# A change to a kernel

A Trainium2 kernel in raw Bass for eight cores. Each change is traced through the code before it is run; then its result is given, and at the end why.

## The kernel

This version passes the check below.

~~~python
import math
from contextlib import ExitStack
import concourse.bass as bass
from concourse import mybir
P = 128
ALU = mybir.AluOpType
ACT = mybir.ActivationFunctionType
F32 = mybir.dt.float32
F32R = mybir.dt.float32r
BF16 = mybir.dt.bfloat16
I32 = mybir.dt.int32
CORES = 8
THD = 2.5
GRAD_ORDER_MIN = 4
EPS = 1e-5
QGROUP = 32
GU_RAW_SLOTS = 7
THIRD_RAW_SLOTS = 6
GU_SLOTS = 3
DOWN_SLOTS = 4
H_SLOTS = 3
GU_BANKS = 4
DOWN_LAG = 2
BRANCH_STEP = 2
WARM_COLUMNS = 512
WARM_START, WARM_STATS, WARM_SCALE, WARM_NORM, WARM_TURN = 7, 2, 2, 1, 3
def block_kernel(nc, x, first, pairs, branch, thirds, q_w, q_scales, q_zeros, bias, out):
    T, H = x.shape
    TILES = T // P
    K = H // P
    GUW = 2 * H
    POINT, DISCOUNT = GUW, GUW + 1
    RAW_W = branch.shape[1]
    POWERS = RAW_W - DISCOUNT + 1
    PAIRS = pairs.shape[0] + first.shape[0] // 2 + 1
    STEPS = thirds.shape[0]
    FFN_CHUNKS = STEPS - 1
    LAST_CHUNK = FFN_CHUNKS - 1
    assert H == 512 and TILES == 2 and POWERS == 1 + 2 * (PAIRS - STEPS)
    def chunk_of(s):
        return None if s == BRANCH_STEP else s - (s > BRANCH_STEP)
    def step_of(f):
        return f + (f >= BRANCH_STEP)
    with ExitStack() as ctx:
        def sb(name, shape, dt):
            return ctx.enter_context(nc.sbuf_tensor(name, shape, dt))
        def bank(name):
            return ctx.enter_context(nc.psum_tensor(name, [P, 512], F32))
        def sem(name):
            return ctx.enter_context(nc.semaphore(name))
        X = sb("X", [P, TILES, H], F32)
        x_bias = sb("x_bias", [P, TILES, H], F32)
        xhat = sb("xhat", [P, TILES, H], F32)
        xT_hi = sb("xT_hi", [P, K, T], F32R)
        xT_lo = sb("xT_lo", [P, K, T], F32R)
        gu_raw = sb("gu_raw", [P, GU_RAW_SLOTS, RAW_W], F32)
        third_raw = sb("third_raw", [P, THIRD_RAW_SLOTS, H], F32)
        gu_w = sb("gu_w", [P, GU_SLOTS, 2, GUW], F32R)
        down_w = sb("down_w", [P, DOWN_SLOTS, 2, H], F32R)
        fuse_w = sb("fuse_w", [P, 2, POWERS, H], F32R)
        q_val = sb("q_val", [P, K, H], F32)
        q_zero = sb("q_zero", [P, H], F32)
        q_scale = sb("q_scale", [P, H], F32)
        q_split = sb("q_split", [P, 2, K, H], F32R)
        silu_gate = sb("silu_gate", [P, 2, T], F32)
        h = sb("h", [P, 2, T], F32)
        hT = sb("hT", [P, H_SLOTS, 2, T], F32R)
        power = sb("power", [P, POWERS, T], F32)
        kept = sb("kept", [P, T], F32)
        delta = sb("delta", [P, T], F32)
        abs_delta = sb("abs_delta", [P, T], F32)
        rT = sb("rT", [P, POWERS, 2, T], F32R)
        out_sb = sb("out_sb", [P, TILES, H], F32)
        bias_sb = sb("bias_sb", [P, H], F32)
        ident = sb("ident", [P, P], F32)
        warm = sb("warm", [P, P], BF16)
        x1_sum = sb("x1_sum", [P, TILES], F32)
        x1_mean = sb("x1_mean", [P, TILES], F32)
        bn = sb("bn", [P, 2 * TILES, 6], F32)
        mean_var = sb("mean_var", [P, 2 * TILES, 2], F32)
        var_eps = sb("var_eps", [P, 2 * TILES], F32)
        rstd = sb("rstd", [P, 2 * TILES], F32)
        minus_half = sb("minus_half", [P, 1], F32)
        lp = sb("lp", [P, 1], F32)
        minus_disc = sb("minus_disc", [P, POWERS - 1], F32)
        e_base = sb("e_base", [P, POWERS - 1], F32)
        coef = sb("coef", [P, POWERS - 1], F32)
        sum_bank = [bank(f"sum_bank{i}") for i in range(TILES)]
        turn_bank = [bank(f"turn_bank{i}") for i in range(TILES)]
        gu_bank = [bank(f"gu_bank{i}") for i in range(GU_BANKS)]
        FIRST = [(0, 0, K // 2, turn_bank[0]), (0, K // 2, K // 2, gu_bank[2]), (1, 0, K, turn_bank[1])]
        SECOND = [(0, 0, K, turn_bank[0]), (1, 0, K // 2, turn_bank[1]), (1, K // 2, K // 2, gu_bank[-1])]
        x_loaded = [sem(f"x_loaded{i}") for i in range(TILES)]
        point_copied = sem("point_copied")
        silu_set = sem("silu_set")
        bias_loaded = sem("bias_loaded")
        half_loaded = [sem(f"half_loaded{i}") for i in range(2)]
        gu_loaded = [sem(f"gu_loaded{i}") for i in range(GU_RAW_SLOTS)]
        third_loaded = [sem(f"third_loaded{i}") for i in range(THIRD_RAW_SLOTS)]
        q_loaded = sem("q_loaded")
        const_set = sem("const_set")
        warm_set = sem("warm_set")
        ident_ready = sem("ident_ready")
        bn_ready = sem("bn_ready")
        mean_ready = sem("mean_ready")
        var_eps_ready = sem("var_eps_ready")
        rstd_ready = sem("rstd_ready")
        xhat_ready = [sem(f"xhat_ready{n}") for n in range(2)]
        turned = [sem(f"turned{n}") for n in range(2)]
        xT_hi_ready = [[sem(f"xT_hi_ready{n}{p}") for p in range(len(turns))]
                       for n, turns in enumerate((FIRST, SECOND))]
        xT_lo_ready = [sem(f"xT_lo_ready{n}") for n in range(2)]
        minus_disc_ready = sem("minus_disc_ready")
        coef_ready = sem("coef_ready")
        gu_hi = sem("gu_hi")
        first_gu_lo = sem("first_gu_lo")
        gu_lo = sem("gu_lo")
        third_hi = sem("third_hi")
        third_lo = sem("third_lo")
        gu_done = sem("gu_done")
        silu_done = sem("silu_done")
        first_tile_done = sem("first_tile_done")
        first_silu_done = sem("first_silu_done")
        first_h_ready = sem("first_h_ready")
        first_h_turned = sem("first_h_turned")
        h_ready = sem("h_ready")
        h_hi = sem("h_hi")
        h_lo = sem("h_lo")
        down_done = sem("down_done")
        delta_ready = sem("delta_ready")
        abs_ready = sem("abs_ready")
        up_copied = sem("up_copied")
        power_ready = sem("power_ready")
        r_hi = sem("r_hi")
        r_lo = sem("r_lo")
        q_sub = sem("q_sub")
        q_mul = sem("q_mul")
        q_hi = sem("q_hi")
        q_lo = sem("q_lo")
        sum_done = sem("sum_done")
        x1_ready = sem("x1_ready")
        x1_mean_ready = sem("x1_mean_ready")
        bias_added = sem("bias_added")
        linear_done = sem("linear_done")
        out_ready = sem("out_ready")
        stored = sem("stored")
        def gu_hi_count(s, half=1):
            return 2 * s + half + 1 if s < 2 else s + 3
        def gu_lo_count(s, half=1):
            return half + 1 if s < 2 else s + 1
        first_bank = [gu_bank[0], sum_bank[1]]
        def power_count(m):
            return m if m <= GRAD_ORDER_MIN else m + 1
        def parts_with(i, k):
            return [p for p, (tile, k0, ks, _) in enumerate(SECOND) if tile == i and k0 <= k < k0 + ks]
        def token_tile(i):
            return slice(i * P, (i + 1) * P)
        Q_STEP = 10
        Q_HALF = K // 2
        POWERS_AT = {BRANCH_STEP + m: [m] for m in range(1, POWERS)}
        SPLITS_AT = {BRANCH_STEP + m + 2: [m] for m in range(POWERS)}
        HALF = H // 2
        OUT_PARTS = [(0, 0, H), (1, 0, HALF), (1, HALF, HALF)]
        block = ctx.enter_context(nc.Block())
        @block.sync
        def _(sp):
            def load_gu(i):
                slot = i % GU_RAW_SLOTS
                if i >= GU_RAW_SLOTS:
                    if i == GU_RAW_SLOTS:
                        sp.wait_ge(first_gu_lo, 2)
                    else:
                        sp.wait_ge(gu_lo, gu_lo_count(i - GU_RAW_SLOTS))
                    if i - GU_RAW_SLOTS == BRANCH_STEP:
                        sp.wait_ge(point_copied, 1)
                        sp.wait_ge(minus_disc_ready, 1)
                if i == BRANCH_STEP:
                    sp.dma_start(gu_raw[:, slot, :], branch[:, :]).then_inc(gu_loaded[slot], 16)
                else:
                    sp.dma_start(gu_raw[:, slot, 0:GUW], pairs[i - 2 - (i > BRANCH_STEP), :, :]) \
                        .then_inc(gu_loaded[slot], 16)
            def load_third(i):
                slot = i % THIRD_RAW_SLOTS
                if i >= THIRD_RAW_SLOTS:
                    sp.wait_ge(third_lo, i - THIRD_RAW_SLOTS + 1)
                sp.dma_start(third_raw[:, slot, :], thirds[i, :, :]).then_inc(third_loaded[slot], 16)
            def load_q():
                sp.dma_start(q_val[:, :, :].rearrange("p k n -> p (k n)").bitcast(I32), q_w[:, :]) \
                    .then_inc(q_loaded, 16)
                for dst, src in ((q_zero, q_zeros), (q_scale, q_scales)):
                    groups = src.shape[0]
                    sp.dma_start(dst[:, :], src.unsqueeze(1).to_broadcast([groups, P // groups, H])) \
                        .then_inc(q_loaded, 16)
            for i in range(TILES):
                sp.dma_start(X[:, i, :], x[i * P:(i + 1) * P, :]).then_inc(x_loaded[i], 16)
            for i in range(2):
                sp.dma_start(gu_raw[:, i, 0:H], first[2 * i, :, :]).then_inc(half_loaded[i], 16)
                sp.dma_start(gu_raw[:, i, H:GUW], first[2 * i + 1, :, :]).then_inc(gu_loaded[i], 16)
            for i in range(2, PAIRS):
                load_gu(i)
                if 0 <= i - 2 < STEPS:
                    load_third(i - 2)
            load_q()
            sp.dma_start(bias_sb[:, :], bias.unsqueeze(0).to_broadcast([P, H])).then_inc(bias_loaded, 16)
            for n, (i, c, w) in enumerate(OUT_PARTS):
                sp.wait_ge(out_ready, n + 1)
                sp.dma_start(out[i * P:(i + 1) * P, c:c + w], out_sb[:, i, c:c + w]).then_inc(stored, 16)
            sp.wait_ge(stored, 16 * len(OUT_PARTS))
        @block.gpsimd
        def _(pool):
            pool.memset(ident[:, :], 0.0).then_inc(const_set, 1)
            pool.memset(minus_half[:, :], -0.5).then_inc(const_set, 1)
            pool.memset(e_base[:, :], math.e).then_inc(const_set, 1)
            pool.wait_ge(const_set, 3)
            pool.affine_select(out=ident[:, :], in_=ident[:, :], compare_op=ALU.not_equal, fill=1.0,
                               base=0, pattern=[[-1, P]], channel_multiplier=1).then_inc(ident_ready, 1)
            def inv_std(n):
                pool.wait_ge(var_eps_ready, n + 1)
                pool.tensor_tensor(rstd[:, n:n + 1], var_eps[:, n:n + 1], minus_half[:, :], ALU.pow) \
                    .then_inc(rstd_ready, 1)
            for i in range(TILES):
                inv_std(i)
            pool.wait_ge(gu_loaded[BRANCH_STEP], 16)
            pool.tensor_copy(lp[:, :], gu_raw[:, BRANCH_STEP, POINT:DISCOUNT]).then_inc(point_copied, 1)
            pool.tensor_scalar(minus_disc[:, :], gu_raw[:, BRANCH_STEP, DISCOUNT:RAW_W], -1.0, None, ALU.mult) \
                .then_inc(minus_disc_ready, 1)
            pool.wait_ge(minus_disc_ready, 1)
            pool.tensor_tensor(coef[:, :], e_base[:, :], minus_disc[:, :], ALU.pow).then_inc(coef_ready, 1)
            pool.wait_ge(bias_loaded, 16)
            for i in range(TILES):
                inv_std(TILES + i)
                pool.wait_ge(x1_ready, i + 1)
                pool.tensor_tensor(x_bias[:, i, :], X[:, i, :], bias_sb[:, :], ALU.add) \
                    .then_inc(bias_added, 1)
        @block.scalar
        def _(act):
            def split_turned(n, p):
                i, k, ks, bank = (FIRST, SECOND)[n][p]
                act.wait_ge(turned[n], p + 1)
                act.activation(xT_hi[:, k:k + ks, token_tile(i)],
                               bank[:, 0:ks * P].rearrange("p (k n) -> p k n", k=ks), ACT.Copy) \
                    .then_inc(xT_hi_ready[n][p], 1)
            def half_gu_hi(i, half):
                act.wait_ge((half_loaded, gu_loaded)[half][i], 16)
                cols = slice(half * H, (half + 1) * H)
                act.activation(gu_w[:, i, 0, cols], gu_raw[:, i, cols], ACT.Copy).then_inc(gu_hi, 1)
            def split_gu(i):
                act.wait_ge(gu_loaded[i % GU_RAW_SLOTS], 16 * (i // GU_RAW_SLOTS + 1))
                if i < STEPS:
                    if i >= GU_SLOTS:
                        act.wait_ge(gu_done, i - GU_SLOTS + 1)
                    dst = gu_w[:, i % GU_SLOTS, 0, :]
                else:
                    m = 1 + 2 * (i - STEPS)
                    dst = fuse_w[:, 0, m:m + 2, :].rearrange("p m n -> p (m n)")
                act.activation(dst, gu_raw[:, i % GU_RAW_SLOTS, 0:GUW], ACT.Copy).then_inc(gu_hi, 1)
            def split_third(s):
                act.wait_ge(third_loaded[s % THIRD_RAW_SLOTS], 16 * (s // THIRD_RAW_SLOTS + 1))
                if s == BRANCH_STEP:
                    dst = fuse_w[:, 0, 0, :]
                else:
                    f = chunk_of(s)
                    dst = down_w[:, f % DOWN_SLOTS, 0, :]
                    if f >= DOWN_SLOTS:
                        act.wait_ge(down_done, f - DOWN_SLOTS + 1)
                act.activation(dst, third_raw[:, s % THIRD_RAW_SLOTS, :], ACT.Copy).then_inc(third_hi, 1)
            def first_silu():
                act.wait_ge(first_tile_done, 1)
                act.activation(silu_gate[:, 0, token_tile(0)], first_bank[0][:, 0:P], ACT.Silu) \
                    .then_inc(first_silu_done, 1)
                act.wait_ge(gu_done, 1)
                act.activation(silu_gate[:, 0, token_tile(1)], first_bank[1][:, 0:P], ACT.Silu) \
                    .then_inc(silu_done, 1)
            def silu(s):
                f = chunk_of(s)
                act.wait_ge(gu_done, s + 1)
                if f >= 2:
                    act.wait_ge(h_ready, f - 1)
                act.activation(silu_gate[:, f % 2, :], gu_bank[s % GU_BANKS][:, 0:T], ACT.Silu) \
                    .then_inc(silu_done, 1)
            def split_h(f):
                if f == 0:
                    act.wait_ge(first_h_turned, 1)
                    src = turn_bank[0][:, 0:T]
                else:
                    act.wait_ge(h_ready, f + 1)
                    src = h[:, f % 2, :]
                if f >= H_SLOTS:
                    act.wait_ge(down_done, f - H_SLOTS + 1)
                act.activation(hT[:, f % H_SLOTS, 0, :], src, ACT.Copy).then_inc(h_hi, 1)
            def split_power(m):
                if m == 0:
                    act.wait_ge(up_copied, 1)
                    act.activation(rT[:, 0, 0, :], power[:, 0, :], ACT.Copy).then_inc(r_hi, 1)
                else:
                    act.wait_ge(power_ready, power_count(m))
                    if m == 1:
                        act.wait_ge(coef_ready, 1)
                    act.activation(rT[:, m, 0, :], power[:, m, :], ACT.Copy, scale=coef[:, m - 1:m]) \
                        .then_inc(r_hi, 1)
            def split_q(half):
                act.wait_ge(q_mul, half + 1)
                ks = slice(half * Q_HALF, (half + 1) * Q_HALF)
                act.activation(q_split[:, 0, ks, :], q_val[:, ks, :], ACT.Copy).then_inc(q_hi, 1)
            act.wait_ge(warm_set, 1)
            act.activation(silu_gate[:, 0, 0:1], warm[:, 0:1], ACT.Silu).then_inc(silu_set, 1)
            split_turned(0, 0)
            half_gu_hi(0, 0)
            split_turned(0, 1)
            split_turned(0, 2)
            half_gu_hi(0, 1)
            for half in range(2):
                half_gu_hi(1, half)
            first_silu()
            for s in range(STEPS + 1):
                before = s - 1
                for m in SPLITS_AT.get(s, []):
                    split_power(m)
                if before == BRANCH_STEP:
                    act.wait_ge(delta_ready, 1)
                    act.activation(power[:, 0, :], gu_bank[BRANCH_STEP % GU_BANKS][:, 0:T], ACT.Copy) \
                        .then_inc(up_copied, 1)
                    act.activation(abs_delta[:, :], delta[:, :], ACT.Abs).then_inc(abs_ready, 1)
                elif before > 0:
                    silu(before)
                if before >= 0:
                    split_third(before)
                if before >= 0 and before != BRANCH_STEP:
                    split_h(chunk_of(before))
                if s + 2 < PAIRS:
                    split_gu(s + 2)
            for half in range(2):
                split_q(half)
            for p in range(len(SECOND)):
                split_turned(1, p)
        @block.tensor
        def _(pe):
            def product(ps, pairs, first, last):
                for j, (a, b) in enumerate(pairs):
                    mm = pe.matmul(ps, a, b, start=(first and j == 0), stop=(last and j == len(pairs) - 1))
                return mm
            def turn(n, p):
                i, k0, ks, bank = (FIRST, SECOND)[n][p]
                pe.wait_ge(xhat_ready[n], p + 1)
                for k in range(ks):
                    mm = pe.transpose(bank[:, k * P:(k + 1) * P], xhat[:, i, (k0 + k) * P:(k0 + k + 1) * P],
                                      ident[:, :])
                mm.then_inc(turned[n], 1)
            def warm_up(n, columns=WARM_COLUMNS):
                times = columns // P
                for _ in range(n):
                    pe.matmul(gu_bank[1][:, 0:columns].rearrange("p (j n) -> p j n", j=times), warm[:, :],
                              warm[:, :].unsqueeze(1).to_broadcast([P, times, P]), start=True, stop=True)
            def half_term(s, half, part, xT, first, last):
                for k in range(K):
                    col = half * H + k * P
                    mm = pe.matmul(gu_bank[s % GU_BANKS][:, half * T:(half + 1) * T], gu_w[:, s % GU_SLOTS, part, col:col + P], xT[:, k, :],
                                   start=(first and k == 0), stop=(last and k == K - 1))
                return mm
            def first_turns():
                pe.wait_ge(x_loaded[0], 16)
                warm_up(WARM_STATS)
                pe.wait_ge(mean_ready, 1)
                warm_up(WARM_SCALE)
                pe.wait_ge(rstd_ready, 1)
                warm_up(WARM_NORM)
                turn(0, 0)
                turn(0, 1)
                warm_up(WARM_TURN, WARM_COLUMNS // 2)
                turn(0, 2)
            def first_term(i, ks, part, xT, first=False, last=False):
                for k in ks:
                    mm = pe.matmul(first_bank[i][:, 0:2 * P], xT[:, k, token_tile(i)],
                                   gu_w[:, 0, part, 2 * k * P:2 * (k + 1) * P],
                                   start=(first and k == ks[0]), stop=(last and k == ks[-1]))
                return mm
            def first_gate_up():
                near, far = range(K // 2), range(K // 2, K)
                pe.wait_ge(xT_hi_ready[0][0], 1)
                pe.wait_ge(gu_hi, 1)
                first_term(0, near, 0, xT_hi, first=True)
                pe.wait_ge(xT_lo_ready[0], 1)
                first_term(0, near, 0, xT_lo)
                pe.wait_ge(first_gu_lo, 1)
                first_term(0, near, 1, xT_hi)
                pe.wait_ge(xT_hi_ready[0][2], 1)
                first_term(1, near, 0, xT_hi, first=True)
                first_term(1, near, 1, xT_hi)
                pe.wait_ge(xT_hi_ready[0][1], 1)
                pe.wait_ge(gu_hi, 2)
                first_term(0, far, 0, xT_hi)
                first_term(1, far, 0, xT_hi)
                pe.wait_ge(xT_lo_ready[0], 3)
                first_term(0, far, 0, xT_lo)
                first_term(1, near, 0, xT_lo)
                pe.wait_ge(first_gu_lo, 2)
                first_term(0, far, 1, xT_hi, last=True).then_inc(first_tile_done, 1)
                first_term(1, far, 0, xT_lo)
                first_term(1, far, 1, xT_hi, last=True).then_inc(gu_done, 1)
            def turn_first_h():
                pe.wait_ge(first_h_ready, 1)
                pe.wait_ge(h_ready, 1)
                for i in range(TILES):
                    mm = pe.transpose(turn_bank[0][:, token_tile(i)], h[:, 0, token_tile(i)], ident[:, :])
                mm.then_inc(first_h_turned, 1)
            def gate_up(s):
                if s >= GU_BANKS:
                    last_use = s - GU_BANKS
                    if last_use == BRANCH_STEP:
                        pe.wait_ge(up_copied, 1)
                        pe.wait_ge(delta_ready, 1)
                    else:
                        pe.wait_ge(h_ready, chunk_of(last_use) + 1)
                for half in range(2):
                    if half == 0 or s == 1:
                        pe.wait_ge(gu_hi, gu_hi_count(s, half))
                    half_term(s, half, 0, xT_hi, True, False)
                    half_term(s, half, 0, xT_lo, False, False)
                    if half == 0 or s == 1:
                        pe.wait_ge(gu_lo, gu_lo_count(s, half))
                    mm = half_term(s, half, 1, xT_hi, False, True)
                mm.then_inc(gu_done, 1)
            def into_sum(i, a_hi, a_lo, w_hi, w_lo, first, last):
                return product(sum_bank[i][:, :], [(a_hi, w_hi), (a_hi, w_lo), (a_lo, w_hi)], first, last)
            def down(f, i, last):
                if i == 0:
                    pe.wait_ge(h_lo, f + 1)
                    pe.wait_ge(third_lo, step_of(f) + 1)
                return into_sum(i, hT[:, f % H_SLOTS, 0, token_tile(i)], hT[:, f % H_SLOTS, 1, token_tile(i)],
                                down_w[:, f % DOWN_SLOTS, 0, :], down_w[:, f % DOWN_SLOTS, 1, :],
                                f == 0, last)
            def fuse(m, i):
                if i == 0:
                    pe.wait_ge(r_lo, m + 1)
                    if m == 0:
                        pe.wait_ge(third_lo, BRANCH_STEP + 1)
                    else:
                        pe.wait_ge(gu_lo, gu_lo_count(STEPS + (m - 1) // 2))
                into_sum(i, rT[:, m, 0, token_tile(i)], rT[:, m, 1, token_tile(i)],
                         fuse_w[:, 0, m, :], fuse_w[:, 1, m, :], False, False)
            def linear(n, hook=None):
                i, c, w = OUT_PARTS[n]
                for t, (xT, part) in enumerate([(xT_hi, 0), (xT_hi, 1), (xT_lo, 0)]):
                    if t == 0 and n == 0:
                        pe.wait_ge(q_hi, 2)
                    if t == 1 and n == 0:
                        pe.wait_ge(q_lo, 2)
                    for k in range(K):
                        for p in parts_with(i, k):
                            if t == 0:
                                pe.wait_ge(xT_hi_ready[1][p], 1)
                            if t == 2:
                                pe.wait_ge(xT_lo_ready[1], p + 1)
                        mm = pe.matmul(gu_bank[n][:, 0:w], xT[:, k, token_tile(i)], q_split[:, part, k, c:c + w],
                                       start=(t == 0 and k == 0), stop=(t == 2 and k == K - 1))
                        if hook is not None:
                            hook(t * K + k)
                mm.then_inc(linear_done, 1)
            pe.wait_ge(warm_set, 1)
            warm_up(WARM_START)
            pe.wait_ge(ident_ready, 1)
            first_turns()
            first_gate_up()
            gate_up(1)
            turn_first_h()
            for s in range(2, STEPS + DOWN_LAG):
                if s < STEPS:
                    gate_up(s)
                f = chunk_of(s - DOWN_LAG)
                if f is not None and f != LAST_CHUNK:
                    for i in range(TILES):
                        mm = down(f, i, False)
                    mm.then_inc(down_done, 1)
            for i in range(TILES):
                for m in range(POWERS):
                    fuse(m, i)
                    if i == 1 and m == 4:
                        turn(1, 0)
                down(LAST_CHUNK, i, True).then_inc(sum_done, 1)
            def turn_last(j):
                if j in (8, 9):
                    turn(1, 1 + j - 8)
            pe.wait_ge(h_ready, FFN_CHUNKS)
            linear(0, turn_last)
            linear(1)
            linear(2)
        @block.vector
        def _(dve):
            def stats(n, i):
                dve.bn_stats(bn[:, n, :], X[:, i, :]).then_inc(bn_ready, 1)
                dve.wait_ge(bn_ready, n + 1)
                dve.bn_aggr(mean_var[:, n, :], bn[:, n, :]).then_inc(mean_ready, 1)
                dve.wait_ge(mean_ready, n + 1)
                dve.tensor_scalar(var_eps[:, n:n + 1], mean_var[:, n, 1:2], EPS, None, ALU.add) \
                    .then_inc(var_eps_ready, 1)
            def split_turned(n, p):
                i, k, ks, bank = (FIRST, SECOND)[n][p]
                dve.wait_ge(xT_hi_ready[n][p], 1)
                dve.tensor_tensor(xT_lo[:, k:k + ks, token_tile(i)],
                                  bank[:, 0:ks * P].rearrange("p (k n) -> p k n", k=ks),
                                  xT_hi[:, k:k + ks, token_tile(i)].bitcast(F32), ALU.subtract) \
                    .then_inc(xT_lo_ready[n], 1)
            def half_gu_split(i, half):
                dve.wait_ge(gu_hi, gu_hi_count(i, half))
                cols = slice(half * H, (half + 1) * H)
                dve.tensor_tensor(gu_w[:, i, 1, cols], gu_raw[:, i, cols], gu_w[:, i, 0, cols].bitcast(F32),
                                  ALU.subtract).then_inc(gu_lo if i else first_gu_lo, 1)
            def split_gu(i):
                dve.wait_ge(gu_hi, gu_hi_count(i))
                if i < STEPS:
                    hi, lo = gu_w[:, i % GU_SLOTS, 0, :], gu_w[:, i % GU_SLOTS, 1, :]
                else:
                    m = 1 + 2 * (i - STEPS)
                    hi, lo = (fuse_w[:, part, m:m + 2, :].rearrange("p m n -> p (m n)") for part in range(2))
                dve.tensor_tensor(lo, gu_raw[:, i % GU_RAW_SLOTS, 0:GUW], hi.bitcast(F32), ALU.subtract) \
                    .then_inc(gu_lo, 1)
            def split_third(s):
                dve.wait_ge(third_hi, s + 1)
                if s == BRANCH_STEP:
                    hi, lo = fuse_w[:, 0, 0, :], fuse_w[:, 1, 0, :]
                else:
                    slot = chunk_of(s) % DOWN_SLOTS
                    hi, lo = down_w[:, slot, 0, :], down_w[:, slot, 1, :]
                dve.tensor_tensor(lo, third_raw[:, s % THIRD_RAW_SLOTS, :], hi.bitcast(F32), ALU.subtract) \
                    .then_inc(third_lo, 1)
            def first_gated():
                for i, silus, ready in ((0, first_silu_done, first_h_ready), (1, silu_done, h_ready)):
                    dve.wait_ge(silus, 1)
                    dve.tensor_tensor(h[:, 0, token_tile(i)], first_bank[i][:, P:2 * P],
                                      silu_gate[:, 0, token_tile(i)], ALU.mult).then_inc(ready, 1)
            def gated(s):
                f = chunk_of(s)
                dve.wait_ge(silu_done, f + 1)
                if f >= 2:
                    dve.wait_ge(h_hi, f - 1)
                    dve.wait_ge(h_lo, f - 1)
                dve.tensor_tensor(h[:, f % 2, :], gu_bank[s % GU_BANKS][:, T:2 * T], silu_gate[:, f % 2, :],
                                  ALU.mult).then_inc(h_ready, 1)
            def split_h(f):
                dve.wait_ge(h_hi, f + 1)
                src = turn_bank[0][:, 0:T] if f == 0 else h[:, f % 2, :]
                dve.tensor_tensor(hT[:, f % H_SLOTS, 1, :], src,
                                  hT[:, f % H_SLOTS, 0, :].bitcast(F32), ALU.subtract).then_inc(h_lo, 1)
            def branch_delta():
                dve.wait_ge(gu_done, BRANCH_STEP + 1)
                dve.wait_ge(point_copied, 1)
                dve.tensor_scalar(delta[:, :], gu_bank[BRANCH_STEP % GU_BANKS][:, T:2 * T], lp[:, 0:1], None,
                                  ALU.subtract).then_inc(delta_ready, 1)
                dve.wait_ge(delta_ready, 1)
            def next_power(m):
                if m == 1:
                    dve.wait_ge(up_copied, 1)
                else:
                    dve.wait_ge(power_ready, power_count(m) - 1)
                src = kept[:, :] if m == GRAD_ORDER_MIN + 1 else power[:, m - 1, :]
                dve.tensor_tensor(power[:, m, :], src, delta[:, :], ALU.mult).then_inc(power_ready, 1)
                if m == GRAD_ORDER_MIN:
                    dve.wait_ge(abs_ready, 1)
                    dve.wait_ge(power_ready, m)
                    dve.scalar_tensor_tensor(out=kept[:, :], in0=abs_delta[:, :], scalar=THD,
                                             in1=power[:, m, :], op0=ALU.is_le, op1=ALU.mult) \
                        .then_inc(power_ready, 1)
            def split_power(m):
                dve.wait_ge(r_hi, m + 1)
                hi = rT[:, m, 0, :].bitcast(F32)
                if m == 0:
                    dve.tensor_tensor(rT[:, 0, 1, :], power[:, 0, :], hi, ALU.subtract).then_inc(r_lo, 1)
                else:
                    dve.scalar_tensor_tensor(out=rT[:, m, 1, :], in0=power[:, m, :], scalar=coef[:, m - 1:m],
                                             in1=hi, op0=ALU.mult, op1=ALU.subtract).then_inc(r_lo, 1)
            def over_half(tile):
                return tile[:, :].unsqueeze(1).to_broadcast([P, Q_HALF, H])
            def centre_q(half):
                dve.wait_ge(q_loaded, 48)
                ks = slice(half * Q_HALF, (half + 1) * Q_HALF)
                dve.tensor_tensor(q_val[:, ks, :], q_val[:, ks, :].bitcast(I32), over_half(q_zero), ALU.subtract) \
                    .then_inc(q_sub, 1)
            def scale_q(half):
                dve.wait_ge(q_sub, half + 1)
                ks = slice(half * Q_HALF, (half + 1) * Q_HALF)
                dve.tensor_tensor(q_val[:, ks, :], q_val[:, ks, :], over_half(q_scale), ALU.mult) \
                    .then_inc(q_mul, 1)
            def split_q(half):
                dve.wait_ge(q_hi, half + 1)
                ks = slice(half * Q_HALF, (half + 1) * Q_HALF)
                dve.tensor_tensor(q_split[:, 1, ks, :], q_val[:, ks, :], q_split[:, 0, ks, :].bitcast(F32),
                                  ALU.subtract).then_inc(q_lo, 1)
            def first_norm(p):
                i, k, ks, _ = FIRST[p]
                dve.wait_ge(rstd_ready, i + 1)
                cols = slice(k * P, (k + ks) * P)
                dve.tensor_scalar(xhat[:, i, cols], X[:, i, cols], mean_var[:, i, 0:1], rstd[:, i:i + 1],
                                  ALU.subtract, ALU.mult).then_inc(xhat_ready[0], 1)
            dve.memset(warm[:, :], 1.0).then_inc(warm_set, 1)
            for i in range(TILES):
                dve.wait_ge(x_loaded[i], 16)
                stats(i, i)
            for p in range(len(FIRST)):
                first_norm(p)
            split_turned(0, 0)
            half_gu_split(0, 0)
            split_turned(0, 1)
            split_turned(0, 2)
            half_gu_split(0, 1)
            for half in range(2):
                half_gu_split(1, half)
            first_gated()
            for s in range(STEPS + 1):
                before = s - 1
                if before == BRANCH_STEP:
                    branch_delta()
                elif before > 0:
                    gated(before)
                for m in POWERS_AT.get(s, []):
                    next_power(m)
                for m in SPLITS_AT.get(s, []):
                    split_power(m)
                if before >= 0:
                    split_third(before)
                if before >= 0 and before != BRANCH_STEP:
                    split_h(chunk_of(before))
                if s + 2 < PAIRS:
                    split_gu(s + 2)
                if Q_STEP <= s < Q_STEP + 2:
                    centre_q(s - Q_STEP)
            for half in range(2):
                scale_q(half)
            for half in range(2):
                split_q(half)
            def finish(n):
                i, c, w = OUT_PARTS[n]
                dve.wait_ge(linear_done, n + 1)
                dve.wait_ge(bias_added, i + 1)
                dve.scalar_tensor_tensor(out=out_sb[:, i, c:c + w], in0=gu_bank[n][:, 0:w],
                                         scalar=rstd[:, TILES + i:TILES + i + 1],
                                         in1=x_bias[:, i, c:c + w], op0=ALU.mult, op1=ALU.add) \
                    .then_inc(out_ready, 1)
            for i in range(TILES):
                dve.wait_ge(sum_done, i + 1)
                dve.scalar_tensor_tensor(out=X[:, i, :], in0=sum_bank[i][:, :], scalar=1.0, in1=X[:, i, :],
                                         op0=ALU.mult, op1=ALU.add, accum_out=x1_sum[:, i:i + 1]) \
                    .then_inc(x1_ready, 1)
                dve.wait_ge(x1_ready, i + 1)
                dve.tensor_scalar(x1_mean[:, i:i + 1], x1_sum[:, i:i + 1], 1.0 / H, None, ALU.mult) \
                    .then_inc(x1_mean_ready, 1)
                dve.wait_ge(x1_mean_ready, i + 1)
                parts = [p for p in range(len(SECOND)) if SECOND[p][0] == i]
                for p in parts:
                    cols = slice(SECOND[p][1] * P, (SECOND[p][1] + SECOND[p][2]) * P)
                    dve.tensor_scalar(xhat[:, i, cols], X[:, i, cols], x1_mean[:, i:i + 1], None,
                                      ALU.subtract).then_inc(xhat_ready[1], 1)
                stats(TILES + i, i)
                for p in parts:
                    split_turned(1, p)
            for n in range(len(OUT_PARTS)):
                finish(n)
def kernel(**inputs):
    import numpy as np
    import concourse.bacc as bacc
    from concourse.bass_utils import run_bass_kernel_spmd
    given = {k.replace("L0_", ""): np.asarray(v) for k, v in inputs.items()}
    shape = given["attn_hidden_states"].shape
    H = shape[-1]
    x = given["attn_hidden_states"].reshape(CORES, -1, H)
    F = given["attn_ffn_gate_w"].shape[0]
    padded = -(-F // P) * P
    K = H // P
    order = np.arange(H).reshape(P, K).T.reshape(-1)
    def pad(w):
        return np.concatenate([w, np.zeros((padded - F, H), w.dtype)])
    def by_chunk(w):
        return w[:, order].reshape(-1, P, K, P).transpose(0, 3, 2, 1).reshape(-1, P, H)
    def steps(ffn, branch):
        return np.concatenate([ffn[:BRANCH_STEP], branch, ffn[BRANCH_STEP:]])
    gate_up = steps(np.concatenate([by_chunk(pad(given["attn_ffn_gate_w"])),
                                    by_chunk(pad(given["attn_ffn_up_w"]))], axis=2),
                    np.concatenate([by_chunk(given["attn_up_w"]), by_chunk(given["attn_gate_w"])], axis=2))
    fuse = given["attn_fuse_weight"][order].transpose(2, 1, 0)
    fuse_count = fuse.shape[0]
    fuse = fuse.reshape(-1, 2, P, H).transpose(0, 2, 1, 3).reshape(-1, P, 2 * H)
    x = x[:, :, order]
    arrays = {
        "x": x[0],
        "first": np.concatenate([gate_up[0].reshape(P, 2, 2, K // 2, P).transpose(2, 0, 3, 1, 4).reshape(2, P, H),
                                 gate_up[1].reshape(P, 2, H).transpose(1, 0, 2)]),
        "pairs": np.concatenate([gate_up[2:BRANCH_STEP], gate_up[BRANCH_STEP + 1:], fuse]),
        "branch": np.concatenate([gate_up[BRANCH_STEP], given["attn_local_point"][:, None],
                                  np.broadcast_to(given["attn_discount_factor"], (P, fuse_count))], axis=1),
        "thirds": steps(pad(given["attn_ffn_down_w"][order].T).reshape(-1, P, H),
                        given["attn_local_approx_output"][order].T[None]),
        "q_w": given["ffn_qweight"][order].T.reshape(P, K * H),
        "q_scales": given["ffn_scales"].reshape(H, -1)[order].T,
        "q_zeros": given["ffn_zeros"].reshape(H, -1)[order].T,
        "bias": given["ffn_bias"][order],
    }
    arrays = {k: np.ascontiguousarray(v) for k, v in arrays.items()}
    nc = bacc.Bacc("TRN2", target_bir_lowering=False, num_devices=CORES)
    args = [nc.dram_tensor(k, v.shape, mybir.dt.from_np(v.dtype), kind="ExternalInput").ap()
            for k, v in arrays.items()]
    args.append(nc.dram_tensor("out", x[0].shape, mybir.dt.float32, kind="ExternalOutput").ap())
    block_kernel(nc, *args)
    r = run_bass_kernel_spmd(nc, [dict(arrays, x=np.ascontiguousarray(x[c])) for c in range(CORES)],
                             core_ids=list(range(CORES)))
    out = np.concatenate([r.results[c]["out"] for c in range(CORES)])
    return out[:, np.argsort(order)].reshape(shape)
~~~

## The check

Each version is built for the chip and then run in the instruction-level simulator with its race detector on. The run must end, and the outputs must be finite and agree with the reference within bounds. A version can fail by a data race, a semaphore race, a deadlock, NaN or inf, wrong values, a read of memory that it has not written, or a refusal by the build. The simulator fills memory that was never written with NaN and refuses most reads of bytes that still belong to an earlier tile.

## Change 1, to the kernel above

~~~diff
--- before.py
+++ after.py
@@ -23,7 +23,7 @@
 DOWN_LAG = 2
 BRANCH_STEP = 2
 WARM_COLUMNS = 512
-WARM_START, WARM_STATS, WARM_SCALE, WARM_NORM, WARM_TURN = 7, 2, 2, 1, 3
+WARM_START, WARM_STATS, WARM_NORM, WARM_TURN = 7, 2, 1, 4
 def block_kernel(nc, x, first, pairs, branch, thirds, q_w, q_scales, q_zeros, bias, out):
     T, H = x.shape
     TILES = T // P
@@ -62,6 +62,9 @@
         q_zero = sb("q_zero", [P, H], F32)
         q_scale = sb("q_scale", [P, H], F32)
         q_split = sb("q_split", [P, 2, K, H], F32R)
+        scale_rows = sb("scale_rows", [P, T], F32)
+        scale_cols = sb("scale_cols", [P, T], F32)
+        gate = sb("gate", [P, 2, T], F32)
         silu_gate = sb("silu_gate", [P, 2, T], F32)
         h = sb("h", [P, 2, T], F32)
         hT = sb("hT", [P, H_SLOTS, 2, T], F32R)
@@ -117,6 +120,12 @@
         gu_lo = sem("gu_lo")
         third_hi = sem("third_hi")
         third_lo = sem("third_lo")
+        scale_spread = sem("scale_spread")
+        scale_turned = sem("scale_turned")
+        scale_ready = sem("scale_ready")
+        gate_done = sem("gate_done")
+        gate_scaled = sem("gate_scaled")
+        branch_scaled = sem("branch_scaled")
         gu_done = sem("gu_done")
         silu_done = sem("silu_done")
         first_tile_done = sem("first_tile_done")
@@ -220,6 +229,9 @@
                     .then_inc(rstd_ready, 1)
             for i in range(TILES):
                 inv_std(i)
+            pool.wait_ge(rstd_ready, TILES)
+            pool.tensor_copy(scale_rows[:, :].rearrange("p (i n) -> p i n", i=TILES),
+                             rstd[:, 0:TILES].unsqueeze(2).to_broadcast([P, TILES, P])).then_inc(scale_spread, 1)
             pool.wait_ge(gu_loaded[BRANCH_STEP], 16)
             pool.tensor_copy(lp[:, :], gu_raw[:, BRANCH_STEP, POINT:DISCOUNT]).then_inc(point_copied, 1)
             pool.tensor_scalar(minus_disc[:, :], gu_raw[:, BRANCH_STEP, DISCOUNT:RAW_W], -1.0, None, ALU.mult) \
@@ -266,18 +278,21 @@
                 act.activation(dst, third_raw[:, s % THIRD_RAW_SLOTS, :], ACT.Copy).then_inc(third_hi, 1)
             def first_silu():
                 act.wait_ge(first_tile_done, 1)
-                act.activation(silu_gate[:, 0, token_tile(0)], first_bank[0][:, 0:P], ACT.Silu) \
+                act.wait_ge(rstd_ready, TILES)
+                act.activation(silu_gate[:, 0, token_tile(0)], first_bank[0][:, 0:P], ACT.Silu, scale=rstd[:, 0:1]) \
                     .then_inc(first_silu_done, 1)
                 act.wait_ge(gu_done, 1)
-                act.activation(silu_gate[:, 0, token_tile(1)], first_bank[1][:, 0:P], ACT.Silu) \
+                act.activation(silu_gate[:, 0, token_tile(1)], first_bank[1][:, 0:P], ACT.Silu, scale=rstd[:, 1:2]) \
                     .then_inc(silu_done, 1)
+            def copy_scale():
+                act.wait_ge(scale_turned, 1)
+                act.activation(scale_cols[:, :], turn_bank[0][:, T:2 * T], ACT.Copy).then_inc(scale_ready, 1)
             def silu(s):
                 f = chunk_of(s)
-                act.wait_ge(gu_done, s + 1)
+                act.wait_ge(gate_scaled, f)
                 if f >= 2:
                     act.wait_ge(h_ready, f - 1)
-                act.activation(silu_gate[:, f % 2, :], gu_bank[s % GU_BANKS][:, 0:T], ACT.Silu) \
-                    .then_inc(silu_done, 1)
+                act.activation(silu_gate[:, f % 2, :], gate[:, f % 2, :], ACT.Silu).then_inc(silu_done, 1)
             def split_h(f):
                 if f == 0:
                     act.wait_ge(first_h_turned, 1)
@@ -311,6 +326,7 @@
             half_gu_hi(0, 1)
             for half in range(2):
                 half_gu_hi(1, half)
+            copy_scale()
             first_silu()
             for s in range(STEPS + 1):
                 before = s - 1
@@ -321,14 +337,14 @@
                     act.activation(power[:, 0, :], gu_bank[BRANCH_STEP % GU_BANKS][:, 0:T], ACT.Copy) \
                         .then_inc(up_copied, 1)
                     act.activation(abs_delta[:, :], delta[:, :], ACT.Abs).then_inc(abs_ready, 1)
-                elif before > 0:
-                    silu(before)
                 if before >= 0:
                     split_third(before)
                 if before >= 0 and before != BRANCH_STEP:
                     split_h(chunk_of(before))
                 if s + 2 < PAIRS:
                     split_gu(s + 2)
+                if 0 < s < STEPS and s != BRANCH_STEP:
+                    silu(s)
             for half in range(2):
                 split_q(half)
             for p in range(len(SECOND)):
@@ -361,13 +377,16 @@
                 pe.wait_ge(x_loaded[0], 16)
                 warm_up(WARM_STATS)
                 pe.wait_ge(mean_ready, 1)
-                warm_up(WARM_SCALE)
-                pe.wait_ge(rstd_ready, 1)
                 warm_up(WARM_NORM)
                 turn(0, 0)
                 turn(0, 1)
                 warm_up(WARM_TURN, WARM_COLUMNS // 2)
                 turn(0, 2)
+            def turn_scales():
+                pe.wait_ge(scale_spread, 1)
+                for i in range(TILES):
+                    mm = pe.transpose(turn_bank[0][:, T + i * P:T + (i + 1) * P], scale_rows[:, token_tile(i)], ident[:, :])
+                mm.then_inc(scale_turned, 1)
             def first_term(i, ks, part, xT, first=False, last=False):
                 for k in ks:
                     mm = pe.matmul(first_bank[i][:, 0:2 * P], xT[:, k, token_tile(i)],
@@ -381,6 +400,7 @@
                 first_term(0, near, 0, xT_hi, first=True)
                 pe.wait_ge(xT_lo_ready[0], 1)
                 first_term(0, near, 0, xT_lo)
+                turn_scales()
                 pe.wait_ge(first_gu_lo, 1)
                 first_term(0, near, 1, xT_hi)
                 pe.wait_ge(xT_hi_ready[0][2], 1)
@@ -419,6 +439,8 @@
                     if half == 0 or s == 1:
                         pe.wait_ge(gu_lo, gu_lo_count(s, half))
                     mm = half_term(s, half, 1, xT_hi, False, True)
+                    if half == 0 and s != BRANCH_STEP:
+                        mm.then_inc(gate_done, 1)
                 mm.then_inc(gu_done, 1)
             def into_sum(i, a_hi, a_lo, w_hi, w_lo, first, last):
                 return product(sum_bank[i][:, :], [(a_hi, w_hi), (a_hi, w_lo), (a_lo, w_hi)], first, last)
@@ -491,6 +513,7 @@
                 dve.wait_ge(bn_ready, n + 1)
                 dve.bn_aggr(mean_var[:, n, :], bn[:, n, :]).then_inc(mean_ready, 1)
                 dve.wait_ge(mean_ready, n + 1)
+            def add_eps(n):
                 dve.tensor_scalar(var_eps[:, n:n + 1], mean_var[:, n, 1:2], EPS, None, ALU.add) \
                     .then_inc(var_eps_ready, 1)
             def split_turned(n, p):
@@ -544,8 +567,10 @@
             def branch_delta():
                 dve.wait_ge(gu_done, BRANCH_STEP + 1)
                 dve.wait_ge(point_copied, 1)
-                dve.tensor_scalar(delta[:, :], gu_bank[BRANCH_STEP % GU_BANKS][:, T:2 * T], lp[:, 0:1], None,
-                                  ALU.subtract).then_inc(delta_ready, 1)
+                dve.tensor_tensor(delta[:, :], gu_bank[BRANCH_STEP % GU_BANKS][:, T:2 * T], scale_cols[:, :],
+                                  ALU.mult).then_inc(branch_scaled, 1)
+                dve.wait_ge(branch_scaled, 1)
+                dve.tensor_scalar(delta[:, :], delta[:, :], lp[:, 0:1], None, ALU.subtract).then_inc(delta_ready, 1)
                 dve.wait_ge(delta_ready, 1)
             def next_power(m):
                 if m == 1:
@@ -585,18 +610,29 @@
                 ks = slice(half * Q_HALF, (half + 1) * Q_HALF)
                 dve.tensor_tensor(q_split[:, 1, ks, :], q_val[:, ks, :], q_split[:, 0, ks, :].bitcast(F32),
                                   ALU.subtract).then_inc(q_lo, 1)
-            def first_norm(p):
+            def centre(p):
                 i, k, ks, _ = FIRST[p]
-                dve.wait_ge(rstd_ready, i + 1)
                 cols = slice(k * P, (k + ks) * P)
-                dve.tensor_scalar(xhat[:, i, cols], X[:, i, cols], mean_var[:, i, 0:1], rstd[:, i:i + 1],
-                                  ALU.subtract, ALU.mult).then_inc(xhat_ready[0], 1)
+                dve.tensor_scalar(xhat[:, i, cols], X[:, i, cols], mean_var[:, i, 0:1], None,
+                                  ALU.subtract).then_inc(xhat_ready[0], 1)
+            def scale_gate(s):
+                f = chunk_of(s)
+                dve.wait_ge(gate_done, f)
+                if f == 1:
+                    dve.wait_ge(scale_ready, 1)
+                if f >= 2:
+                    dve.wait_ge(silu_done, f - 1)
+                dve.tensor_tensor(gate[:, f % 2, :], gu_bank[s % GU_BANKS][:, 0:T], scale_cols[:, :], ALU.mult) \
+                    .then_inc(gate_scaled, 1)
             dve.memset(warm[:, :], 1.0).then_inc(warm_set, 1)
             for i in range(TILES):
                 dve.wait_ge(x_loaded[i], 16)
                 stats(i, i)
-            for p in range(len(FIRST)):
-                first_norm(p)
+                for p in range(len(FIRST)):
+                    if FIRST[p][0] == i:
+                        centre(p)
+            for i in range(TILES):
+                add_eps(i)
             split_turned(0, 0)
             half_gu_split(0, 0)
             split_turned(0, 1)
@@ -619,6 +655,8 @@
                     split_third(before)
                 if before >= 0 and before != BRANCH_STEP:
                     split_h(chunk_of(before))
+                if 0 < s < STEPS and s != BRANCH_STEP:
+                    scale_gate(s)
                 if s + 2 < PAIRS:
                     split_gu(s + 2)
                 if Q_STEP <= s < Q_STEP + 2:
@@ -637,7 +675,7 @@
                     .then_inc(out_ready, 1)
             for i in range(TILES):
                 dve.wait_ge(sum_done, i + 1)
-                dve.scalar_tensor_tensor(out=X[:, i, :], in0=sum_bank[i][:, :], scalar=1.0, in1=X[:, i, :],
+                dve.scalar_tensor_tensor(out=X[:, i, :], in0=sum_bank[i][:, :], scalar=rstd[:, i:i + 1], in1=X[:, i, :],
                                          op0=ALU.mult, op1=ALU.add, accum_out=x1_sum[:, i:i + 1]) \
                     .then_inc(x1_ready, 1)
                 dve.wait_ge(x1_ready, i + 1)
@@ -650,6 +688,7 @@
                     dve.tensor_scalar(xhat[:, i, cols], X[:, i, cols], x1_mean[:, i:i + 1], None,
                                       ALU.subtract).then_inc(xhat_ready[1], 1)
                 stats(TILES + i, i)
+                add_eps(TILES + i)
                 for p in parts:
                     split_turned(1, p)
             for n in range(len(OUT_PARTS)):
~~~

### Trace

1. The diff, hunk by hunk.
- Constants: `WARM_SCALE` is gone and `WARM_TURN` becomes 4.
- New SBUF: `scale_rows` and `scale_cols` [P, T] F32, and `gate` [P, 2, T] F32.
- New semaphores: `scale_spread`, `scale_turned`, `scale_ready`, `gate_done`, `gate_scaled`, `branch_scaled`.
- Pool copies `rstd[:, 0:TILES]` broadcast into `scale_rows`.
- ACT: `first_silu` takes `scale=rstd`; `copy_scale` reads `turn_bank[0][:, T:2 * T]`; `silu(s)` waits on `gate_scaled`, reads `gate`, and moves to the end of loop trip s.
- PE: `first_turns` loses the `rstd_ready` wait; `turn_scales` is added; `gate_up` increments `gate_done` after half 0.
- DVE: `stats` loses the epsilon add, which becomes `add_eps`; `first_norm` becomes `centre`; `branch_delta` is scaled first; `scale_gate` is new; the final sum uses `scalar=rstd[:, i:i + 1]`.

2. Algebra. xT now holds centred x without rstd. The gate is scaled before Silu. Up stays unscaled in h, so the down product carries 1/rstd per token. In the branch, `power[:, 0, :]` is unscaled up and `delta` is scaled, so every power is linear in unscaled up. All of `sum_bank[i]` is multiplied at the end by `rstd[:, i:i + 1]`, with tokens on partitions. The values agree with the old formula; nothing is wrong here.

3. Warm-ups and centring. The name `WARM_SCALE` was used only in `first_turns`, and that line is removed. Order on DVE is stats 0, centre(0), centre(1), stats 1, centre(2), so `xhat_ready[0]` reaches 1, 2, 3 in FIRST's order. `centre` reads `mean_var` after `dve.wait_ge(mean_ready, n + 1)` inside `stats`. `add_eps(0)` and `add_eps(1)` follow, and Pool's `inv_std` waits for counts 1 and 2. Sound.

4. Does DVE still reach the final read of `rstd[:, i:i + 1]` ordered after Pool's write, now that its `rstd_ready` wait is removed? ACT does `act.wait_ge(rstd_ready, TILES)` before the first Silu, and DVE's `first_gated` waits on `first_silu_done`. The order is carried through ACT.

5. `scale_rows`. Pool waits `rstd_ready` at 2 before its copy, so a read by another Q7 core is not an issue. PE waits `scale_spread`. The transposed output has column p equal to rstd of token p on every partition, which is what `scale_cols` needs. Operands are SBUF for Pool and PSUM for ACT's read, both legal.

6. `turn_bank[0]` is shared: columns 0..255 hold the first turn and 256..511 now hold the scales. Can PE's transposes meet ACT or DVE reads of that bank? Before `turn_scales` PE has waited `xT_hi_ready[0][0]` (ACT's read) and `xT_lo_ready[0]` at 1 (DVE's read). Afterwards ACT's `copy_scale` precedes `first_silu` on the FIFO ACT queue, and PE's next write, `turn_first_h`, waits `first_h_ready` and `h_ready`, which come after both Silus. This bank is kept apart. The open accumulation group is in `gu_bank[0]`, so a cleared flag in `turn_bank[0]` does not touch it.

7. Slots of `gate` and counts. f=1 waits `gate_done` 1 and `scale_ready`; f=2 (s=3) waits `gate_done` 2 and `silu_done` 1; f=3 (s=4) waits `gate_done` 3 and `silu_done` 2, which is silu of f=1, the earlier reader of slot 1. `silu` waits `gate_scaled` f. The counts match, since `gate_up(0)` and the branch give no increment.

8. Deadlock? At trip s DVE waits for half 0 of `gate_up(s)`, whose low weights come from DVE's `split_gu(s)` in trip s-2, and PE's preceding `down` needs `h_lo` for step s-3, made in trip s-2. No cycle is seen. PE's early wait on Pool through `scale_spread` depends only on `add_eps`, which precedes DVE's first split.

9. `scale_gate(s)` reads `gu_bank[s % GU_BANKS][:, 0:T]` after `gate_done`. What is PE doing then? After `mm.then_inc(gate_done, 1)` it goes straight into half 1, which writes `gu_bank[s % GU_BANKS][:, half * T:(half + 1) * T]`, columns 256..511 of the same 2 KiB bank. Nothing makes half 1 wait for `gate_scaled`. The Trainium skill's PSUM page says that a TensorE write and a VectorE read of one bank and quadrant at once collide even at disjoint columns.
- Trip s=1: DVE first does `split_h(0)`, which waits `h_hi`, ACT's split after `first_h_turned`, and `turn_first_h` follows `gate_up(1)` on PE; matmuls complete in program order, so half 1 is finished. Trip 1 is safe.
- Trip s=3: apart from `gate_done`, which follows half 0 alone, DVE's last tie to PE is `branch_delta`'s `gu_done` at 3, which covers steps 0..2 only. Bank 3 is read while the twelve half-1 matmuls of step 3 run into bank 3. Unordered.

10. The removed wait in `silu`: `act.wait_ge(gu_done, s + 1)`. Who relied on it? `gated(s)` waits only `silu_done` f+1 (and `h_hi`, `h_lo`), then reads `gu_bank[s % GU_BANKS][:, T:2 * T]`, the up half. Formerly `silu_done` implied `gu_done`. Now the chain is `gate_done`, `gate_scaled`, `silu_done`, all following half 0 alone.
- `gated(1)` in trip 2: covered as in step 9, by `turn_first_h`.
- `gated(3)` in trip 4: could another wait supply `gu_done` 4? ACT's `split_gu(5)` in trip 3 waits `gu_done` 5-3+1 = 3; DVE inherits that through `gu_hi`. Step 3's completion is count 4. `split_gu(6)`, which would wait 4, comes later in trip 4. `split_h` and `split_third` give no such tie. So DVE's read of columns 256..511 of bank 3 is unordered with PE's accumulation into those very bytes.
- Middle trips and the last, `gated(STEPS - 1)`, have the same gap.

11. The rest, briefly. `branch_delta` still waits `gu_done`, and its in-place second step waits `branch_scaled`. Its `scale_cols` read follows `scale_ready`, already waited at f=1. Growth in SBUF is 4 KiB per partition; POWERS depends on unseen input shapes, so the total cannot be formed.

12. Weighing. Steps 9 and 10 both give unordered accesses from step 3 onward, on every schedule: a same-bank overlap, then a same-bytes read against a matmul write. Wrong values could follow from a partial up half, but the race detector should report the unordered access first. The forecast is a data race in PSUM, first at `scale_gate(3)` or `gated(3)`.

Verdict before the run: it fails with a data race (chance of passing: 3 in 100).

### Result

The version failed with a data race.

~~~text
PsumBankConflict: PSUM bank conflict (core 0): DVE READ(gu_bank3) and the earlier PE WRITE(gu_bank3) both use PSUM bank 7, partitions 0-31, and nothing orders them: the earlier instruction is PE instruction #128 and engine DVE is only synchronized with PE instructions through #116.
Prior Instruction I-459 :  PE Matmult out=[dt.float32@gu_bank3_set+256:[[512, 128], [1, 256]]] in=[dt.float32r@xT_hi_set+768:[[1024, 128], [1, 256]], dt.float32r@gu_w_set+1920:[[6144, 128], [1, 128]]] start_tensor_calc=False stop_tensor_calc=True tile_size=(128, 128) tile_position=(0, 0)  update:S[gu_done]++1
Current Instruction I-919 : DVE TensorTensor wait:S[silu_done]>=1 out=[dt.float32@gate_set:[[512, 128], [1, 256]]] in=[dt.float32@gu_bank3_set:[[512, 128], [1, 256]], dt.float32@scale_cols_set:[[256, 128], [1, 256]]] op=AluOpType.mult  update:S[gate_scaled]++1
~~~

## Trying a fix

Steps 9 and 10 found this: DVE I-919 reads columns 0 to 255 of `gu_bank3` (bank 7) while PE #128, I-459, writes from +256; DVE is ordered only through #116. The last half-1 matmul must precede `scale_gate`; waiting on `gu_done` there also restores what `gated` lost.

~~~diff
--- before.py
+++ after.py
@@ -124,5 +124,4 @@
         scale_turned = sem("scale_turned")
         scale_ready = sem("scale_ready")
-        gate_done = sem("gate_done")
         gate_scaled = sem("gate_scaled")
         branch_scaled = sem("branch_scaled")
@@ -440,6 +439,4 @@
                         pe.wait_ge(gu_lo, gu_lo_count(s, half))
                     mm = half_term(s, half, 1, xT_hi, False, True)
-                    if half == 0 and s != BRANCH_STEP:
-                        mm.then_inc(gate_done, 1)
                 mm.then_inc(gu_done, 1)
             def into_sum(i, a_hi, a_lo, w_hi, w_lo, first, last):
@@ -618,5 +615,5 @@
             def scale_gate(s):
                 f = chunk_of(s)
-                dve.wait_ge(gate_done, f)
+                dve.wait_ge(gu_done, s + 1)
                 if f == 1:
                     dve.wait_ge(scale_ready, 1)
~~~

`gu_done` at s + 1 covers both halves of step s, and `gate_scaled` then `silu_done` carry that order to `gated(s)`. Half 1 needs no split beyond what half 0 needs, apart from step 1, whose splits precede the loop, so the later wait adds no deadlock. The next writer of the bank still waits `h_ready`. The remaining risk is a fault in the scale path that the race hid, but its counts and algebra hold. Chance of passing: 91 in 100.

The patched version passed the check.

The run confirms that with `scale_gate` waiting on `gu_done` at s + 1 the check passes and no deadlock follows; the patched version was not run on a chip. The patch cures the fault: DVE reads the bank only after PE's last matmul of that step. It gives up the overlap of gate scaling with half 1. The centring without `rstd` and the later scaling stay. Removing the increment and the semaphore is tidying that no run tested alone.

## Why change 1 failed

A TensorE write and a VectorE read of one PSUM bank and quadrant need an order even where their columns are disjoint; the Trainium skill's PSUM page gives the rule. Before the change, `act.wait_ge(gu_done, s + 1)` stood ahead of the Silu read, and `gated` inherited it through `silu_done`.

A chip would be harmed if the accesses overlap: the skill reports `PSUM_COLLISION` and mostly wrong read data for such a pair.

The trace in hindsight. Step 9 decided it: half 1 is not held for `scale_gate`, trip 1 is shielded by `turn_first_h`, and step 3 is the first exposed. The first run reported that pair.

Step 10's second fault, `gated(3)` reading columns 256 to 511 without `gu_done` 4, follows from the code, but no run shows it. The patched version lacks it, since `scale_gate(3)` waits for `gu_done` 4 in trip 3, earlier on the same DVE stream.

Step 6 takes the order of `copy_scale` before `first_silu` on the ACT queue as proof that its read of `turn_bank[0]` has finished. The patched run raised no conflict there, which shows that the detector accepts this order and does not show more.

To carry over. When a semaphore is moved to the middle of a group of matmuls so that a reader can start early, check whether the remaining matmuls write the same PSUM bank and 32-partition quadrant, even at other columns. Also check which later readers had inherited the old, later wait.
